# A change to a kernel

A Trainium2 kernel in Tile. Each change is traced through the code before it is run; then its result is given, and at the end why.

## The inputs

From the reference program:

~~~python
kernel_name = 'mk_macaron_d1_jaxref_r2_d80416'
_drawn_inputs = setup_inputs
def setup_inputs(seed: int=0):
    np.random.seed(seed)
    _w = jnp.asarray
    def _L0_attn_setup():
        import jax, jax.numpy as jnp
        import numpy as np
        BSZ, T, D, N, R = (2, 1024, 1024, 16, 128)
        key = jax.random.key(seed)
        ks = jax.random.split(key, 5)
        x = jax.random.normal(ks[0], (BSZ, T, D), dtype=jnp.float32)
        W_xproj = jax.random.normal(ks[1], (R + 2 * N, D), dtype=jnp.float32) * 0.02
        W_dt = jax.random.normal(ks[2], (D, R), dtype=jnp.float32) * 0.02
        b_dt = jnp.exp(jax.random.uniform(ks[3], (D,), minval=np.log(0.001), maxval=np.log(0.1)).astype(jnp.float32))
        A_log = jax.random.normal(ks[4], (D, N), dtype=jnp.float32) * 0.01
        D_param = jnp.ones((D,), dtype=jnp.float32)
        return {'x': x, 'W_xproj': W_xproj, 'W_dt': W_dt, 'b_dt': b_dt, 'A_log': A_log, 'D_param': D_param}
    _L0_attn_in = _L0_attn_setup()
    def _L0_ffn_setup():
        import jax, jax.numpy as jnp
        import numpy as np
        TOPK = 4
        key = jax.random.key(seed)
        k_x, k_a, k_b, k_w, k_bias = jax.random.split(key, 5)
        b, s, h, j, a, r = (4, 1024, 1024, 1024, 64, 16)
        x = jax.random.normal(k_x, (b, s, h), dtype=jnp.float32)
        A = jax.random.normal(k_a, (a, r, h), dtype=jnp.float32) * 0.02
        B = jax.random.normal(k_b, (a, j, r), dtype=jnp.float32) * 0.02
        W = jax.random.normal(k_w, (j, h), dtype=jnp.float32) * 0.02
        bias = jax.random.normal(k_bias, (j,), dtype=jnp.float32) * 0.02
        return {'x': x, 'A': A, 'B': B, 'W': W, 'bias': bias}
    _L0_ffn_in = _L0_ffn_setup()
    _d = {'L0_attn_x': _L0_attn_in['x'], 'L0_attn_W_xproj': _L0_attn_in['W_xproj'], 'L0_attn_W_dt': _L0_attn_in['W_dt'], 'L0_attn_b_dt': _L0_attn_in['b_dt'], 'L0_attn_A_log': _L0_attn_in['A_log'], 'L0_attn_D_param': _L0_attn_in['D_param'], 'L0_ffn_A': _L0_ffn_in['A'], 'L0_ffn_B': _L0_ffn_in['B'], 'L0_ffn_W': _L0_ffn_in['W'], 'L0_ffn_bias': _L0_ffn_in['bias']}
    _x0 = _d['L0_attn_x']
    _d['L0_attn_x'] = jax.random.normal(jax.random.fold_in(jax.random.key(seed), 1), (2, 2048, 1024), dtype=_x0.dtype)
    del _x0
    return _d
def setup_inputs(seed=0):
    import zlib
    import numpy as np
    out = dict(_drawn_inputs(seed))
    spreads = {'L0_attn_D_param': (1.0, 0.2)}
    factors = {'L0_attn_b_dt': 5.578, 'L0_attn_A_log': 8.0, 'L0_ffn_A': 3.11, 'L0_ffn_bias': 3.66}
    for name, (base, spread) in spreads.items():
        noise = np.random.default_rng([zlib.crc32(name.encode()), seed]).standard_normal(out[name].shape)
        drawn = base * np.exp(spread * noise) if base else spread * noise
        out[name] = jnp.asarray(drawn.astype(out[name].dtype))
    for name, factor in factors.items():
        out[name] = (out[name] * factor).astype(out[name].dtype)
    return out
~~~

## The kernel

This version passes the check below. Lines that stand in the diff are not repeated here, as marked.

~~~python
from contextlib import ExitStack
import concourse.bass as bass
import concourse.tile as tile
from concourse import mybir
from concourse.masks import make_identity
from concourse._compat import with_exitstack
FP = mybir.dt.float32
AF = mybir.ActivationFunctionType
# ... lines 9 to 19 stand in the diff
def macaron_kernel(
    ctx: ExitStack,
    tc: tile.TileContext,
    x: bass.AP,
    wx_t: bass.AP,
    wdt_t: bass.AP,
    b_dt: bass.AP,
    a_log: bass.AP,
    d_param: bass.AP,
    ffn_a_t: bass.AP,
    ffn_b_t: bass.AP,
    ffn_w_t: bass.AP,
    ffn_bias: bass.AP,
    out: bass.AP,
# ... lines 34 to 40 stand in the diff
    NA = AR // RANK
# ... lines 42 to 68 stand in the diff
    for w_sb, w in ((wa, ffn_a_t), (ww, ffn_w_t), (wb, ffn_b_t)):
# ... lines 70 to 213 stand in the diff
                    lhsT=wx[:, k, m0 : m0 + m],
                    rhs=u[:, k, :],
                    start=(k == 0),
                    stop=(k == KC - 1),
# ... lines 218 to 352 stand in the diff
def kernel(
    L0_attn_x,
    L0_attn_W_xproj,
    L0_attn_W_dt,
    L0_attn_b_dt,
    L0_attn_A_log,
    L0_attn_D_param,
    L0_ffn_A,
    L0_ffn_B,
    L0_ffn_W,
    L0_ffn_bias,
):
    import numpy as np
    import concourse.bacc as bacc
# ... lines 367 to 385 stand in the diff
        arrays[f"in_{name}"] = v
        dt = mybir.dt.from_np(v.dtype)
        args.append(nc.dram_tensor(f"in_{name}", v.shape, dt, kind="ExternalInput").ap())
    args.append(nc.dram_tensor("out", L0_attn_x.shape, FP, kind="ExternalOutput").ap())
    with tile.TileContext(nc) as tc:
        macaron_kernel(tc, *args)
    result = run_bass_kernel_spmd(nc, [arrays], core_ids=[0])
    return result.results[0]["out"]
~~~

## The check

Each version is built for the chip and then run in the instruction-level simulator with its race detector on. The run must end, and the outputs must be finite and agree with the reference within bounds. A version can fail by a data race, a semaphore race, a deadlock, NaN or inf, wrong values, a read of memory that it has not written, or a refusal by the build. The simulator fills memory that was never written with NaN and refuses most reads of bytes that still belong to an earlier tile. Tile gives a tile its slot at its first write; tiles of one tag take their slots in the order in which the code first writes them, while other ready work may be reordered; a deadlock over slots is found when the kernel is built.

## Change 1, to the kernel above

~~~diff
--- before.py
+++ after.py
@@ -9,11 +9,15 @@
 ALU = mybir.AluOpType
 AX = mybir.AxisListType
 PSUM = bass.MemoryType.PSUM
+DRAM = bass.MemoryType.DRAM
 P = 128
 TC = 256
 NT = TC // P
 EPS = 1e-5
 TOPK = 4
+LO = 4
+HI = 4
+DB = P // LO
 PADS = (-1.0, -2.0, -3.0, -4.0)
 CHOSEN = -5.0
 @with_exitstack
@@ -34,7 +38,7 @@
 ):
     nc = tc.nc
     BSZ, T, D = x.shape
-    N = a_log.shape[1]
+    N = LO * HI
     R = wdt_t.shape[0]
     AR = ffn_a_t.shape[1]
     RANK = 16
@@ -42,27 +46,33 @@
     KC = D // P
     HC = KC // 2
     HD = D // 2
-    assert R == P and AR == D and T % TC == 0 and N == 16
+    NJ = P // DB
+    assert R == P and AR == D and T % TC == 0 and a_log.shape == (P, KC * NJ * HI)
     const = ctx.enter_context(tc.tile_pool(name="const", bufs=1))
-    xpool = ctx.enter_context(tc.tile_pool(name="xpool", bufs=3))
+    xpool = ctx.enter_context(tc.tile_pool(name="xpool", bufs=7))
     scr = ctx.enter_context(tc.tile_pool(name="scr", bufs=4))
-    tpool = ctx.enter_context(tc.tile_pool(name="tpool", bufs=3))
-    seq = ctx.enter_context(tc.tile_pool(name="seq", bufs=1))
-    scan = ctx.enter_context(tc.tile_pool(name="scan", bufs=2))
-    small = ctx.enter_context(tc.tile_pool(name="small", bufs=3))
-    ps_v = ctx.enter_context(tc.tile_pool(name="ps_v", bufs=1, space=PSUM))
-    ps_o = ctx.enter_context(tc.tile_pool(name="ps_o", bufs=1, space=PSUM))
-    ps_t = ctx.enter_context(tc.tile_pool(name="ps_t", bufs=2, space=PSUM))
-    ps_h = ctx.enter_context(tc.tile_pool(name="ps_h", bufs=2, space=PSUM))
+    lhs = ctx.enter_context(tc.tile_pool(name="lhs", bufs=2))
+    one = ctx.enter_context(tc.tile_pool(name="one", bufs=1))
+    rep = ctx.enter_context(tc.tile_pool(name="rep", bufs=3))
+    scan = ctx.enter_context(tc.tile_pool(name="scan", bufs=3))
+    small = ctx.enter_context(tc.tile_pool(name="small", bufs=2))
+    ps_f = ctx.enter_context(tc.tile_pool(name="ps_f", bufs=4, space=PSUM))
+    ps_a = ctx.enter_context(tc.tile_pool(name="ps_a", bufs=2, space=PSUM))
+    ps_t = ctx.enter_context(tc.tile_pool(name="ps_t", bufs=1, space=PSUM))
+    ps_y = ctx.enter_context(tc.tile_pool(name="ps_y", bufs=1, space=PSUM))
+    dram = ctx.enter_context(tc.tile_pool(name="dram", bufs=2, space=DRAM))
     chunks = [(b, t) for b in range(BSZ) for t in range(0, T, TC)]
-    def load_chunk(c):
+    NCH = len(chunks)
+    xts = {}
+    def load_rows(c, i):
         b, t = chunks[c]
-        xt = xpool.tile([P, NT, D], FP, tag="x", name=f"x_{c}")
-        nc.sync.dma_start(out=xt, in_=x[b, t : t + TC, :].rearrange("(i p) d -> p i d", p=P))
-        return xt
+        xt = xpool.tile([P, D], FP, tag="x", name=f"x_{c}_{i}")
+        nc.sync.dma_start(out=xt, in_=x[b, t + i * P : t + (i + 1) * P, :])
+        xts[c, i] = xt
     ident = const.tile([P, P], FP, name="ident")
     make_identity(nc, ident)
-    xt_first = load_chunk(0)
+    for i in range(NT):
+        load_rows(0, i)
     wa = const.tile([P, KC, AR], FP, name="wa")
     ww = const.tile([P, KC, D], FP, name="ww")
     wb = const.tile([P, KC, D], FP, name="wb")
@@ -70,144 +80,224 @@
         for k in range(KC):
             eng = nc.scalar if k % 2 else nc.sync
             eng.dma_start(out=w_sb[:, k, :], in_=w[k * P : (k + 1) * P, :])
+    half_bias = const.tile([P, D], FP, name="half_bias")
+    nc.sync.dma_start(out=half_bias, in_=ffn_bias.unsqueeze(0).to_broadcast([P, D]))
+    nc.gpsimd.tensor_scalar_mul(half_bias, half_bias, 0.5)
     wx = const.tile([P, KC, R + 2 * N], FP, name="wx")
     nc.sync.dma_start(out=wx, in_=wx_t.rearrange("(k p) r -> p k r", p=P))
     wdt = const.tile([P, D], FP, name="wdt")
-    nc.scalar.dma_start(out=wdt, in_=wdt_t)
+    nc.sync.dma_start(out=wdt, in_=wdt_t)
     bdt = const.tile([P, KC], FP, name="bdt")
     nc.sync.dma_start(out=bdt, in_=b_dt.rearrange("(k p) -> p k", p=P))
     d_bc = const.tile([P, D], FP, name="d_bc")
     nc.sync.dma_start(out=d_bc, in_=d_param.unsqueeze(0).to_broadcast([P, D]))
-    half_bias = const.tile([P, D], FP, name="half_bias")
-    nc.sync.dma_start(out=half_bias, in_=ffn_bias.unsqueeze(0).to_broadcast([P, D]))
-    nc.gpsimd.tensor_scalar_mul(half_bias, half_bias, 0.5)
-    a_neg = const.tile([P, KC, N], FP, name="a_neg")
-    nc.sync.dma_start(out=a_neg, in_=a_log.rearrange("(k p) n -> p k n", p=P))
+    a_neg = const.tile([P, KC, NJ, HI], FP, name="a_neg")
+    nc.sync.dma_start(out=a_neg.rearrange("p q j h -> p (q j h)"), in_=a_log)
     nc.scalar.activation(a_neg, a_neg, AF.Exp)
     nc.vector.tensor_scalar_mul(a_neg, a_neg, -1.0)
+    summer = const.tile([P, DB], FP, name="summer")
+    nc.vector.tensor_reduce(
+        summer, ident.rearrange("p (m l) -> p m l", l=LO), AX.X, ALU.add
+    )
     pads = const.tile([P, len(PADS)], FP, name="pads")
     for j, v in enumerate(PADS):
         nc.gpsimd.memset(pads[:, j : j + 1], v)
-    state = const.tile([P, KC, N], FP, name="state")
+    NORMS = 2
+    norms_of = []
+    for j in range(NORMS):
+        norms = const.tile([P, NA + len(PADS)], FP, name=f"norms_{j}")
+        nc.gpsimd.tensor_copy(norms[:, NA:], pads)
+        norms_of.append(norms)
+    state = const.tile([P, KC, NJ, HI], FP, name="state")
     def layernorm(xt, tag):
-        mv = small.tile([P, NT, 2], FP, tag="mv", name=f"mv_{tag}")
+        stats = small.tile([P, 2, 6], FP, tag="stats", name=f"stats_{tag}")
+        for s in range(2):
+            nc.vector.bn_stats(stats[:, s, :], xt[:, s * HD : (s + 1) * HD])
+        mv = small.tile([P, 2], FP, tag="mv", name=f"mv_{tag}")
+        nc.vector.bn_aggr(mv, stats)
+        ve = small.tile([P, 1], FP, tag="ve", name=f"ve_{tag}")
+        nc.vector.tensor_scalar_add(ve, mv[:, 1:2], EPS)
+        r = small.tile([P, 1], FP, tag="r", name=f"r_{tag}")
+        nc.vector.tensor_scalar(r, ve, -0.5, None, ALU.pow)
+        q = small.tile([P, 1], FP, tag="q", name=f"q_{tag}")
+        nc.vector.tensor_scalar(q, r, r, ve, ALU.mult, ALU.mult)
+        nc.vector.tensor_scalar(q, q, -0.5, 1.5, ALU.mult, ALU.add)
+        nc.vector.tensor_scalar(r, r, q, None, ALU.mult)
+        s = small.tile([P, 1], FP, tag="s", name=f"s_{tag}")
+        nc.vector.tensor_scalar(s, mv[:, 0:1], r, -1.0, ALU.mult, ALU.mult)
+        return r, s
+    def normalized(xt, tag):
+        r, s = layernorm(xt, tag)
+        xn = scr.tile([P, D], FP, tag="scr", name=f"xn_{tag}")
+        nc.scalar.activation(xn, xt, AF.Identity, bias=s, scale=r)
+        return xn
+    def transpose_half(src, dst, g, tag):
+        pt = ps_t.tile([P, HC, P], FP, tag="pt", name=f"pt_{tag}_{g}")
+        for k in range(HC):
+            c0 = (g * HC + k) * P
+            nc.tensor.transpose(pt[:, k, :], src[:, c0 : c0 + P], ident)
+        nc.scalar.copy(dst[:, g * HC : (g + 1) * HC, :], pt)
+    y_done = set()
+    f_done = set()
+    seen = [0]
+    class Tile:
+        def __init__(self, kind, c, i):
+            self.kind, self.c, self.i = kind, c, i
+            self.tag = f"{kind}{c}_{i}"
+            self.started = self.turned = False
+        def ready(self):
+            return self.kind == "f" or self.c in y_done
+        def start(self):
+            if self.started:
+                return
+            self.started = True
+            if self.kind == "f" and (self.c, self.i) not in xts:
+                load_rows(self.c, self.i)
+            xt = xts[self.c, self.i]
+            self.xn = normalized(xt, self.tag)
+            self.xnt = lhs.tile([P, KC, P], FP, tag="xnt", name=f"xnt_{self.tag}")
+            nc.gpsimd.tensor_add(xt, xt, half_bias)
+            self.turns = 0
+        def turn(self):
+            if self.turns < 2:
+                transpose_half(self.xn, self.xnt, self.turns, f"xn_{self.tag}")
+                self.turns += 1
+        def products(self, ps, lhsT, w, start, stop):
+            for h in range(2):
+                for k in range(KC):
+                    nc.tensor.matmul(
+                        ps[h],
+                        lhsT=lhsT[:, k, :],
+                        rhs=w[:, k, h * HD : (h + 1) * HD],
+                        start=start and k == 0,
+                        stop=stop and k == KC - 1,
+                    )
+                    if k % 4 == 3:
+                        yield
+        def square(self, h):
+            if h == 0:
+                self.g = scr.tile([P, AR], FP, tag="scr", name=f"g_{self.tag}")
+            nc.scalar.activation(self.g[:, h * HD : (h + 1) * HD], self.pv[h], AF.Square)
+        def choose(self):
+            norms = norms_of[seen[0] % NORMS]
+            seen[0] += 1
+            nc.vector.tensor_reduce(
+                norms[:, :NA], self.g.rearrange("p (a r) -> p a r", r=RANK), AX.X, ALU.add
+            )
+            top = small.tile([P, 8], FP, tag="top", name=f"top_{self.tag}")
+            nc.vector.max(top, norms[:, :NA])
+            nc.vector.tensor_copy(top[:, TOPK:], pads)
+            self.routes = small.tile(
+                [P, NA + len(PADS)], FP, tag="routes", name=f"routes_{self.tag}"
+            )
+            nc.vector.match_replace(
+                out=self.routes, in_to_replace=top, in_values=norms, imm_value=CHOSEN
+            )
+            nc.vector.tensor_scalar(
+                self.routes, self.routes, CHOSEN, 1.0 / TOPK, ALU.is_equal, ALU.mult
+            )
+        def routed(self):
+            for h in range(2):
+                na = NA // 2
+                nc.vector.tensor_mul(
+                    self.g[:, h * HD : (h + 1) * HD].rearrange("p (a r) -> p a r", r=RANK),
+                    self.pv[h].rearrange("p (a r) -> p a r", r=RANK),
+                    self.routes[:, h * na : (h + 1) * na].unsqueeze(2).to_broadcast([P, na, RANK]),
+                )
+        def summed(self):
+            g = self.g.rearrange("p (a r) -> p a r", r=RANK)
+            v = small.tile([P, RANK], FP, tag="v", name=f"v_{self.tag}")
+            nc.vector.tensor_reduce(v, g.rearrange("p a r -> p r a"), AX.X, ALU.add)
+            nc.gpsimd.tensor_mul(
+                g,
+                self.routes[:, :NA].unsqueeze(2).to_broadcast([P, NA, RANK]),
+                v.unsqueeze(1).to_broadcast([P, NA, RANK]),
+            )
+        def turn_g(self, h):
+            if h == 0:
+                self.gt = one.tile([P, KC, P], FP, tag="gt", name=f"gt_{self.tag}")
+            transpose_half(self.g, self.gt, h, f"g_{self.tag}")
+        def close(self, h):
+            xt = xts[self.c, self.i]
+            cols = slice(h * HD, (h + 1) * HD)
+            nc.vector.scalar_tensor_tensor(
+                xt[:, cols], self.po[h], 0.5, xt[:, cols], ALU.mult, ALU.add
+            )
+            if h == 1:
+                if self.kind == "f":
+                    f_done.add((self.c, self.i))
+                else:
+                    b, t = chunks[self.c]
+                    t += self.i * P
+                    nc.sync.dma_start(out=out[b, t : t + P, :], in_=xt)
+    def ffn_stream(tiles):
+        last = None
+        for n, t in enumerate(tiles):
+            nxt = tiles[n + 1] if n + 1 < len(tiles) else None
+            while not t.ready():
+                yield None
+            t.start()
+            while t.turns < 2:
+                t.turn()
+            t.pv = [ps_f.tile([P, HD], FP, tag="ff", name=f"pv_{t.tag}_{h}") for h in range(2)]
+            for m, _ in enumerate(t.products(t.pv, t.xnt, wa, True, True)):
+                if m in (1, 2) and last:
+                    last.turn_g(m - 1)
+                if m == 2:
+                    t.square(0)
+                yield m in (0, 3)
+            if last:
+                for m, _ in enumerate(last.products(last.po, last.gt, wb, False, True)):
+                    if m == 0:
+                        t.square(1)
+                        if nxt and nxt.ready():
+                            nxt.start()
+                    if m == 1:
+                        t.choose()
+                    if m == 2:
+                        t.routed()
+                        last.close(0)
+                    if m == 3:
+                        t.summed()
+                    yield True
+                last.close(1)
+            else:
+                t.square(1)
+                t.choose()
+                t.routed()
+                t.summed()
+            t.po = [ps_f.tile([P, HD], FP, tag="ff", name=f"po_{t.tag}_{h}") for h in range(2)]
+            for m, _ in enumerate(t.products(t.po, t.xnt, ww, True, False)):
+                if m in (1, 2) and nxt and nxt.ready():
+                    nxt.start()
+                    nxt.turn()
+                yield m in (0, 3)
+            last = t
+        for h in range(2):
+            last.turn_g(h)
+        for m, _ in enumerate(last.products(last.po, last.gt, wb, False, True)):
+            if m == 2:
+                last.close(0)
+            yield True
+        last.close(1)
+    ready = {}
+    def prepare(c):
+        u = one.tile([P, KC, TC], FP, tag="u", name=f"u_{c}")
         for i in range(NT):
-            stats = small.tile([P, 2, 6], FP, tag="stats", name=f"stats_{tag}_{i}")
-            for s in range(2):
-                nc.vector.bn_stats(stats[:, s, :], xt[:, i, s * HD : (s + 1) * HD])
-            nc.vector.bn_aggr(mv[:, i, :], stats)
-        ve = small.tile([P, NT], FP, tag="ve", name=f"ve_{tag}")
-        nc.vector.tensor_scalar_add(ve, mv[:, :, 1], EPS)
-        r = small.tile([P, NT], FP, tag="r", name=f"r_{tag}")
-        nc.scalar.activation(r, ve, AF.Sqrt)
-        nc.vector.reciprocal(r, r)
-        q = small.tile([P, NT], FP, tag="q", name=f"q_{tag}")
-        nc.vector.tensor_mul(q, r, r)
-        nc.vector.tensor_mul(q, q, ve)
-        nc.vector.tensor_scalar(q, q, -0.5, 1.5, ALU.mult, ALU.add)
-        nc.vector.tensor_mul(r, r, q)
-        def rows(i):
-            xn = scr.tile([P, D], FP, tag="scr", name=f"xn_{tag}_{i}")
-            nc.vector.tensor_scalar(
-                xn, xt[:, i, :], mv[:, i, 0:1], r[:, i : i + 1], ALU.subtract, ALU.mult
-            )
-            return xn
-        return rows
-    def transposed(src, dst, tag):
-        for g in range(2):
-            pt = ps_t.tile([P, HC, P], FP, tag="pt", name=f"pt_{tag}_{g}")
-            for k in range(HC):
-                c0 = (g * HC + k) * P
-                nc.tensor.transpose(pt[:, k, :], src[:, c0 : c0 + P], ident)
-            nc.scalar.copy(dst[:, g * HC : (g + 1) * HC, :], pt)
-    def ffn(xt, tag):
-        rows = layernorm(xt, tag)
-        yield
-        for i in range(NT):
-            t = f"{tag}_{i}"
-            xn = rows(i)
-            xnt = tpool.tile([P, KC, P], FP, tag="lhs", name=f"xnt_{t}")
-            transposed(xn, xnt, f"xn_{t}")
-            nc.gpsimd.tensor_add(xt[:, i, :], xt[:, i, :], half_bias)
+            while (c, i) not in f_done:
+                yield
+            xt = xts[c, i]
+            xn = normalized(xt, f"s{c}_{i}")
             yield
-            pv = ps_v.tile([P, AR], FP, tag="pv", name=f"pv_{t}")
-            for k in range(KC):
-                for h in range(2):
-                    nc.tensor.matmul(
-                        pv[:, h * HD : (h + 1) * HD],
-                        lhsT=xnt[:, k, :],
-                        rhs=wa[:, k, h * HD : (h + 1) * HD],
-                        start=(k == 0),
-                        stop=(k == KC - 1),
-                    )
-                if k % 2:
-                    yield
-            sq = scr.tile([P, AR], FP, tag="scr", name=f"sq_{t}")
-            nc.scalar.activation(sq, pv, AF.Square)
-            norms = small.tile([P, NA + len(PADS)], FP, tag="norms", name=f"norms_{t}")
-            nc.vector.tensor_reduce(
-                norms[:, :NA], sq.rearrange("p (a r) -> p a r", r=RANK), AX.X, ALU.add
-            )
-            top = small.tile([P, 8], FP, tag="top", name=f"top_{t}")
-            nc.vector.max(top, norms[:, :NA])
-            nc.gpsimd.tensor_copy(norms[:, NA:], pads)
-            nc.vector.tensor_copy(top[:, TOPK:], pads)
-            routes = small.tile([P, NA + len(PADS)], FP, tag="routes", name=f"routes_{t}")
-            nc.vector.match_replace(
-                out=routes, in_to_replace=top, in_values=norms, imm_value=CHOSEN
-            )
-            nc.vector.tensor_scalar(
-                routes, routes, CHOSEN, 1.0 / TOPK, ALU.is_equal, ALU.mult
-            )
-            routes_bc = routes[:, :NA].unsqueeze(2).to_broadcast([P, NA, RANK])
-            g = scr.tile([P, NA, RANK], FP, tag="scr", name=f"g_{t}")
-            nc.vector.tensor_mul(g, pv.rearrange("p (a r) -> p a r", r=RANK), routes_bc)
-            v = small.tile([P, RANK], FP, tag="v", name=f"v_{t}")
-            nc.vector.tensor_reduce(v, g.rearrange("p a r -> p r a"), AX.X, ALU.add)
-            nc.vector.tensor_mul(g, routes_bc, v.unsqueeze(1).to_broadcast([P, NA, RANK]))
-            po = ps_o.tile([P, D], FP, tag="po", name=f"po_{t}")
-            for k in range(KC):
-                for h in range(2):
-                    nc.tensor.matmul(
-                        po[:, h * HD : (h + 1) * HD],
-                        lhsT=xnt[:, k, :],
-                        rhs=ww[:, k, h * HD : (h + 1) * HD],
-                        start=(k == 0),
-                        stop=False,
-                    )
-                if k % 2:
-                    yield
-            gt = tpool.tile([P, KC, P], FP, tag="lhs", name=f"gt_{t}")
-            transposed(g.rearrange("p a r -> p (a r)"), gt, f"g_{t}")
-            yield
-            for k in range(KC):
-                for h in range(2):
-                    nc.tensor.matmul(
-                        po[:, h * HD : (h + 1) * HD],
-                        lhsT=gt[:, k, :],
-                        rhs=wb[:, k, h * HD : (h + 1) * HD],
-                        start=False,
-                        stop=(k == KC - 1),
-                    )
-                if k % 2:
-                    yield
-            nc.vector.scalar_tensor_tensor(
-                xt[:, i, :], po, 0.5, xt[:, i, :], ALU.mult, ALU.add
-            )
-    def ssm(xt, tag):
-        rows = layernorm(xt, tag)
-        yield
-        u = seq.tile([P, KC, TC], FP, tag="u", name=f"u_{tag}")
-        for i in range(NT):
-            xn = rows(i)
-            transposed(xn, u[:, :, i * P : (i + 1) * P], f"u_{tag}_{i}")
+            for g in range(2):
+                transpose_half(xn, u[:, :, i * P : (i + 1) * P], g, f"u_{c}_{i}")
+                yield
             nc.gpsimd.tensor_mul(xn, xn, d_bc)
-            nc.gpsimd.tensor_add(xt[:, i, :], xt[:, i, :], xn)
-            yield
-        dr = seq.tile([P, TC], FP, tag="dr", name=f"dr_{tag}")
-        bt = seq.tile([N, TC], FP, tag="bt", name=f"bt_{tag}")
-        for dst, m0, m in ((dr, 0, R), (bt, R, N)):
-            pp = ps_t.tile([P, TC], FP, tag="pt", name=f"pp_{tag}_{m0}")
+            nc.gpsimd.tensor_add(xt, xt, xn)
+        dr = one.tile([P, TC], FP, tag="dr", name=f"dr_{c}")
+        bc = one.tile([2 * N, TC], FP, tag="bc", name=f"bc_{c}")
+        for dst, m0, m in ((dr, 0, R), (bc, R, 2 * N)):
+            pp = ps_t.tile([P, TC], FP, tag="pt", name=f"pp_{c}_{m0}")
             for k in range(KC):
                 nc.tensor.matmul(
                     pp[:m, :],
@@ -218,135 +308,182 @@
                 )
             nc.scalar.copy(dst, pp[:m, :])
             yield
-        cm = small.tile([P, NT, N], FP, tag="cm", name=f"cm_{tag}")
-        for i in range(NT):
-            pp = ps_t.tile([P, N], FP, tag="pt", name=f"pc_{tag}_{i}")
-            for k in range(KC):
-                nc.tensor.matmul(
-                    pp,
-                    lhsT=u[:, k, i * P : (i + 1) * P],
-                    rhs=wx[:, k, R + N : R + 2 * N],
-                    start=(k == 0),
-                    stop=(k == KC - 1),
-                )
-            nc.scalar.copy(cm[:, i, :], pp)
-        yield
-        delta = seq.tile([P, KC, TC], FP, tag="delta", name=f"delta_{tag}")
+        bc_d = dram.tile([2 * N, TC], FP, tag="bc_d", name=f"bcd_{c}")
+        nc.sync.dma_start(out=bc_d, in_=bc)
+        du_d = dram.tile([D, 2, TC], FP, tag="du_d", name=f"du_{c}")
         for g in range(2):
-            e = scr.tile([P, HC, TC], FP, tag="scr", name=f"e_{tag}_{g}")
-            for k in range(HC):
-                kc = g * HC + k
-                pz = ps_t.tile([P, TC], FP, tag="pt", name=f"pz_{tag}_{kc}")
-                nc.tensor.matmul(
-                    pz, lhsT=wdt[:, kc * P : (kc + 1) * P], rhs=dr, start=True, stop=True
-                )
-                nc.scalar.activation(e[:, k, :], pz, AF.Abs, bias=bdt[:, kc : kc + 1])
-                nc.vector.tensor_scalar(
-                    delta[:, kc, :], pz, bdt[:, kc : kc + 1], 0.0, ALU.add, ALU.max
-                )
-            dg = delta[:, g * HC : (g + 1) * HC, :]
-            ug = u[:, g * HC : (g + 1) * HC, :]
+            dg = one.tile([P, HC, TC], FP, tag="delta", name=f"delta_{c}_{g}")
+            e = scr.tile([P, HC, TC], FP, tag="scr", name=f"e_{c}_{g}")
+            for k2 in range(HC // 2):
+                pz = ps_t.tile([P, 2, TC], FP, tag="pt", name=f"pz_{c}_{g}_{k2}")
+                for k in range(2):
+                    kc = g * HC + 2 * k2 + k
+                    nc.tensor.matmul(
+                        pz[:, k, :], lhsT=wdt[:, kc * P : (kc + 1) * P], rhs=dr, start=True, stop=True
+                    )
+                for k in range(2):
+                    kk = 2 * k2 + k
+                    bias = bdt[:, g * HC + kk : g * HC + kk + 1]
+                    nc.scalar.activation(e[:, kk, :], pz[:, k, :], AF.Abs, bias=bias)
+                    nc.scalar.activation(dg[:, kk, :], pz[:, k, :], AF.Relu, bias=bias)
+                yield
             nc.scalar.activation(e, e, AF.Exp, scale=-1.0)
-            ln = scr.tile([P, HC, TC], FP, tag="scr", name=f"ln_{tag}_{g}")
+            ln = scr.tile([P, HC, TC], FP, tag="scr", name=f"ln_{c}_{g}")
             nc.scalar.activation(ln, e, AF.Ln, bias=1.0)
-            w = scr.tile([P, HC, TC], FP, tag="scr", name=f"w_{tag}_{g}")
+            w = scr.tile([P, HC, TC], FP, tag="scr", name=f"w_{c}_{g}")
             nc.vector.tensor_scalar(w, e, 1.0, -1.0, ALU.add, ALU.add)
             nc.vector.tensor_sub(w, e, w)
+            yield
             nc.vector.tensor_add(ln, ln, w)
             nc.vector.tensor_add(dg, dg, ln)
+            ug = u[:, g * HC : (g + 1) * HC, :]
             nc.vector.tensor_mul(ug, ug, dg)
+            rows = du_d[g * HD : (g + 1) * HD, :, :].rearrange("(k p) s t -> p s k t", p=P)
+            nc.sync.dma_start(out=rows[:, 0, :, :], in_=dg)
+            nc.sync.dma_start(out=rows[:, 1, :, :], in_=ug)
             yield
-        def add_states(n, g, h):
-            for i in range(NT):
-                ph = ps_h.tile([P, HC, P], FP, tag="ph", name=f"ph_{tag}_{n}_{g}_{i}")
-                for k in range(HC):
-                    nc.tensor.transpose(
-                        ph[:, k, :], h[:, k, i * P : (i + 1) * P], ident
+        ready[c] = (bc_d, du_d)
+    def scans(c):
+        bc_d, du_d = ready.pop(c)
+        b_rep = one.tile([P, HI, TC], FP, tag="b_rep", name=f"b_rep_{c}")
+        c_rep = one.tile([P, HI, TC], FP, tag="c_rep", name=f"c_rep_{c}")
+        for dst, n0 in ((b_rep, 0), (c_rep, N)):
+            rows = bc_d[n0 : n0 + N, :].rearrange("(l h) t -> l (h t)", l=LO)
+            nc.sync.dma_start(
+                out=dst.rearrange("p h t -> p (h t)"),
+                in_=rows.unsqueeze(0).to_broadcast([DB, LO, HI * TC]),
+            )
+        steps = [(q, h) for q in range(KC) for h in range(HI)]
+        reps, das, hs = {}, {}, {}
+        ys = {}
+        def fetch(q):
+            pair = []
+            for jj in range(2):
+                r = rep.tile([P, 2, 2, TC], FP, tag="du", name=f"rep_{c}_{q}_{jj}")
+                for j in range(2):
+                    d0 = q * P + (2 * jj + j) * DB
+                    rows = du_d[d0 : d0 + DB, :, :].rearrange("d s t -> d (s t)")
+                    nc.sync.dma_start(
+                        out=r[:, j, :, :].rearrange("p s t -> p (s t)"),
+                        in_=rows.unsqueeze(1).to_broadcast([DB, LO, 2 * TC]),
                     )
-                acc = xt[:, i, g * HD : (g + 1) * HD]
-                nc.vector.scalar_tensor_tensor(
-                    acc,
-                    ph.rearrange("p k d -> p (k d)"),
-                    cm[:, i, n : n + 1],
-                    acc,
+                pair.append(r)
+            reps[q] = pair
+        def begin(n):
+            q, hi = steps[n]
+            if hi == 0:
+                fetch(q)
+            h = scan.tile([P, NJ, TC], FP, tag="h", name=f"h_{c}_{q}_{hi}")
+            hs[n] = h
+            b_bc = b_rep[:, hi, :].unsqueeze(1).to_broadcast([P, 2, TC])
+            for jj in range(2):
+                nc.vector.tensor_mul(h[:, 2 * jj : 2 * jj + 2, :], reps[q][jj][:, :, 1, :], b_bc)
+            das[n] = []
+            for jj in range(2):
+                da = ps_a.tile([P, 2, TC], FP, tag="da", name=f"da_{c}_{q}_{hi}_{jj}")
+                for j in range(2):
+                    nc.scalar.activation(
+                        da[:, j, :],
+                        reps[q][jj][:, j, 0, :],
+                        AF.Exp,
+                        scale=a_neg[:, q, 2 * jj + j, hi : hi + 1],
+                    )
+                das[n].append(da)
+        def middle(n):
+            q, hi = steps[n]
+            h = hs[n]
+            for j in range(NJ):
+                nc.vector.tensor_tensor_scan(
+                    h[:, j, :],
+                    das[n][j // 2][:, j % 2, :],
+                    h[:, j, :],
+                    state[:, q, j, hi : hi + 1],
                     ALU.mult,
                     ALU.add,
                 )
-        late = None
-        for n in range(N):
-            pb = ps_t.tile([P, TC], FP, tag="pt", name=f"pb_{tag}_{n}")
-            nc.tensor.matmul(
-                pb,
-                lhsT=ident[:N, n : n + 1].to_broadcast([N, P]),
-                rhs=bt,
-                start=True,
-                stop=True,
-            )
-            bb = small.tile([P, TC], FP, tag="bb", name=f"bb_{tag}_{n}")
-            nc.scalar.copy(bb, pb)
-            for g in range(2):
-                t = f"{tag}_{n}_{g}"
-                da = scan.tile([P, HC, TC], FP, tag="da", name=f"da_{t}")
-                h = scan.tile([P, HC, TC], FP, tag="h", name=f"h_{t}")
-                nc.vector.tensor_mul(
-                    h,
-                    u[:, g * HC : (g + 1) * HC, :],
-                    bb.unsqueeze(1).to_broadcast([P, HC, TC]),
+            nc.gpsimd.tensor_copy(state[:, q, :, hi : hi + 1], h[:, :, TC - 1 : TC])
+            nc.gpsimd.tensor_mul(
+                h, h, c_rep[:, hi, :].unsqueeze(1).to_broadcast([P, NJ, TC])
+            )
+        def end(n):
+            q, hi = steps[n]
+            if n % (2 * HI) == 0:
+                ys[q // 2] = ps_y.tile([P, 2, TC], FP, tag="y", name=f"y_{c}_{q // 2}")
+            y = ys[q // 2]
+            for j in range(NJ):
+                nc.tensor.matmul(
+                    y[j * DB : (j + 1) * DB, q % 2, :],
+                    lhsT=summer,
+                    rhs=hs[n][:, j, :],
+                    start=(hi == 0),
+                    stop=(hi == HI - 1),
                 )
-                for k in range(HC):
-                    kc = g * HC + k
-                    nc.scalar.activation(
-                        da[:, k, :], delta[:, kc, :], AF.Exp, scale=a_neg[:, kc, n : n + 1]
+            if n % (2 * HI) == 2 * HI - 1:
+                ysb = one.tile([P, 2, TC], FP, tag="ysb", name=f"ysb_{c}_{q // 2}")
+                nc.scalar.copy(ysb, y)
+                ys[q // 2] = ysb
+        def add(q2):
+            pt = ps_t.tile([P, NT, 2, P], FP, tag="pt", name=f"py_{c}_{q2}")
+            for i in range(NT):
+                for qq in range(2):
+                    nc.tensor.transpose(
+                        pt[:, i, qq, :], ys[q2][:, qq, i * P : (i + 1) * P], ident
                     )
-                    nc.vector.tensor_tensor_scan(
-                        h[:, k, :],
-                        da[:, k, :],
-                        h[:, k, :],
-                        state[:, kc, n : n + 1],
-                        ALU.mult,
-                        ALU.add,
-                    )
-                nc.gpsimd.tensor_copy(
-                    state[:, g * HC : (g + 1) * HC, n : n + 1], h[:, :, TC - 1 : TC]
-                )
-                if late:
-                    add_states(*late)
-                late = (n, g, h)
-                yield
-        add_states(*late)
+            for i in range(NT):
+                cols = xts[c, i][:, 2 * q2 * P : (2 * q2 + 2) * P]
+                nc.vector.tensor_add(cols, pt[:, i, :, :].rearrange("p q d -> p (q d)"), cols)
+        begin(0)
+        for n in range(len(steps)):
+            if n + 1 < len(steps):
+                begin(n + 1)
+            middle(n)
+            yield
+            if n:
+                end(n - 1)
+            if n % (2 * HI) == 2 and n > 2:
+                add(n // (2 * HI) - 1)
+        end(len(steps) - 1)
         yield
-    def store_chunk(c, xt):
+        add(KC // 2 - 1)
+        y_done.add(c)
+    order = [("f", 0), ("f", 1), ("f", 2)]
+    for c in range(NCH):
+        order.append(("g", c))
+        if c + 3 < NCH:
+            order.append(("f", c + 3))
+    stream = ffn_stream([Tile(kind, c, i) for kind, c in order for i in range(NT)])
+    done = object()
+    ctx.enter_context(tc.manual_schedule())
+    def advance(prep):
+        may = next(stream, done)
+        if may in (None, done):
+            return False
+        if may and prep is not None:
+            next(prep, None)
+        return True
+    while (0, NT - 1) not in f_done:
+        advance(None)
+    prep = prepare(0)
+    while 0 not in ready:
+        advance(prep)
+        next(prep, None)
+    for c in range(NCH):
         b, t = chunks[c]
-        nc.sync.dma_start(
-            out=out[b, t : t + TC, :].rearrange("(i p) d -> p i d", p=P), in_=xt
-        )
-    def beside(c):
-        if c:
-            yield from ffn(xts[c - 1], f"g{c - 1}")
-            store_chunk(c - 1, xts[c - 1])
-        if c + 1 < len(chunks):
-            xts[c + 1] = load_chunk(c + 1)
-            yield from ffn(xts[c + 1], f"f{c + 1}")
-    def weave(main, side, per_step):
-        due = 0.0
-        for _ in main:
-            due += per_step
-            while due >= 1.0:
-                next(side, None)
-                due -= 1.0
-        for _ in side:
-            pass
-    xts = {0: xt_first}
-    for _ in ffn(xts[0], "f0"):
-        pass
-    for c, (b, t) in enumerate(chunks):
         if t == 0:
             nc.gpsimd.memset(state, 0.0)
-        weave(ssm(xts[c], f"s{c}"), beside(c), 1.5)
-    last = len(chunks) - 1
-    for _ in ffn(xts[last], f"g{last}"):
+        prep = prepare(c + 1) if c + 1 < NCH else None
+        blocks = 20 if c == 0 else 48 if c + 2 < NCH else 24
+        due = 0.0
+        for _ in scans(c):
+            due += blocks / 33
+            while due >= 1.0:
+                advance(prep)
+                due -= 1.0
+        while prep is not None and c + 1 not in ready:
+            advance(prep)
+            next(prep, None)
+    while next(stream, done) is not done:
         pass
-    store_chunk(last, xts[last])
 _INS = [
     "x", "wx_t", "wdt_t", "b_dt", "a_log", "d_param", "ffn_a_t", "ffn_b_t", "ffn_w_t", "ffn_bias",
 ]
@@ -367,19 +504,22 @@
     from concourse.bass_utils import run_bass_kernel_spmd
     a, r, h = L0_ffn_A.shape
     j = L0_ffn_B.shape[1]
+    a_log = np.reshape(L0_attn_A_log, (h // DB, DB, LO, HI))
     laid = {
         "x": L0_attn_x,
         "wx_t": np.transpose(L0_attn_W_xproj),
         "wdt_t": np.transpose(L0_attn_W_dt),
         "b_dt": L0_attn_b_dt,
-        "a_log": L0_attn_A_log,
+        "a_log": np.reshape(np.transpose(a_log, (1, 2, 0, 3)), (P, h // DB * HI)),
         "d_param": L0_attn_D_param,
         "ffn_a_t": np.transpose(np.reshape(L0_ffn_A, (a * r, h))),
         "ffn_b_t": np.reshape(np.transpose(L0_ffn_B, (0, 2, 1)), (a * r, j)),
         "ffn_w_t": np.transpose(L0_ffn_W),
         "ffn_bias": L0_ffn_bias,
     }
-    nc = bacc.Bacc("TRN2", target_bir_lowering=False, num_devices=1)
+    nc = bacc.Bacc(
+        "TRN2", target_bir_lowering=False, num_devices=1, dynamic_dma_scratch_size=1024
+    )
     arrays, args = {}, []
     for name in _INS:
         v = np.ascontiguousarray(laid[name])
~~~

### Trace

1. The hunks, in order.
 - Header: adds `DRAM`, `LO = 4`, `HI = 4`, `DB = 32`. `N` becomes 16 and `NJ` 4.
 - Pools: `xpool` 7, `lhs` 2, `one` 1, `rep` 3, `scan` 3, `small` 2. PSUM `ps_f` 4, `ps_a` 2, `ps_t` 1, `ps_y` 1. A DRAM pool of 2.
 - Constants: `a_neg` relaid, `summer`, and two fixed `norms` tiles.
 - `layernorm` uses `pow`.
 - The FFN becomes `Tile` plus `ffn_stream`.
 - The SSM becomes `prepare` and `scans`, with states spread over partitions and a DRAM bounce.
 - The driver enters `tc.manual_schedule()`.
 - The host relays `a_log` and sets `dynamic_dma_scratch_size=1024`.

2. SBUF bytes per partition.
 - Const: three weights 98304; `half_bias`, `wdt`, `d_bc` 12288; `wx` 5120; `ident` 512; `a_neg` 512; `state` 512; `summer` 128; `bdt` 32; `pads` 16; `norms` 544. Sum 117968.
 - `xpool` 28672, `scr` 16384, `lhs` 8192.
 - `one`: gt 4096, u 8192, dr 1024, bc 1024, delta 4096, b_rep 4096, c_rep 4096, ysb 2048. Sum 28672.
 - `rep` 12288, `scan` 12288, `small` about 1216 with padding.
 - The total is about 225700. The Trainium skill's SBUF page gives 224 KiB = 229376 active. Less 1024 of scratch, 228352 remain, so it fits by about 2.6 KB. With the usual 16 KiB of scratch it would not fit. No DMA is issued from gpsimd in the printed code, so the small ring is not pressed.

3. PSUM. The sum 4+2+1+1 = 8 banks is exact.

4. Does one `start` clear another open group?
 - `po` opens with ww (`start and k == 0`) and continues with wb (`False, True`). Each half owns a bank, so nothing else clears it.
 - In `y`, quadrant j holds column halves q%2 = 0 and 1. The second half starts at hi=0 of the odd q, after `stop` of the even q. Clearing bits leaves the data, by the Trainium skill's PSUM page.
 - The output starts at partitions 0, 32, 64, 96 with 32 columns of `summer`, which is legal.
 - The two `pz` groups are each one matmul.

5. Layout.
 - Host `a_log` (h//32, 32, 4, 4) transposed (1,2,0,3) gives partition d*4+lo and column (q*4+j)*4+hi. This matches `a_neg[:, q, j, hi]`.
 - `b_rep` uses "(l h) t -> l (h t)", so partition d*4+l holds n = 4l+h, the same n as `a_log`.
 - `rows.unsqueeze(1).to_broadcast([DB, LO, ...])` puts channel d on partitions 4d..4d+3.
 - `summer[p, m]` is 1 for p//4 == m, so y row j*32+m is channel q*128+j*32+m.
 - `add` writes columns 256*q2 to 256*q2+255. All agree.

6. Values. `tensor_scalar(r, ve, -0.5, None, ALU.pow)` plus one Newton step gives 1/sqrt. The bias s = -mean*r matches `Identity(scale*x+bias)`. `Relu` plus log1p(exp(-|z|)) is softplus, with the earlier correction kept. `prepare` reads `u` for dr and bc before `tensor_mul(ug, ug, dg)`. `xt` gains xn*D in `prepare` and C·h in `add`. The sum is the same.

7. Operands. `tensor_tensor_scan` takes `da` from PSUM and h from SBUF, one PSUM tensor. `routed`, `close` and `add` also read one each. The gpsimd operations touch only SBUF. Exp into PSUM is fp32.

8. Slots of h, rep and x.
 - At n, `begin(n+1)` writes h[n+1] while n and n-1 live. `end(n-2)` came at trip n-1. Three suffice.
 - `fetch(q+1)` comes after every reader of reps[q], since the last of them stand in `begin(4q+3)`. Three suffice.
 - x: f0 to f2 take six and x_3_0 the seventh. x_3_1 starts in f3_0's body, after g0_0 was stored in g0_1's body.
 - `ff`: pv of t stands beside po of last, four. po of t follows `last.close(1)`.

9. Slots of `da`. `begin(0)` takes both slots. `begin(1)` writes two more before `middle(0)` is written. Does this hang? The ACT Exp waits for DVE scans of step 0. Those scans need da[0] and h[0], already made, and the preceding DVE multiplies for h[1] do not read da[1]. With separate engine queues no cycle closes here.

10. Slots of `scr` (4).
 - The first prepare begins at the W0 point (first ww yield) of tile f1_0. Each loop trip does `advance(prep)` and `next(prep)`.
 - prepare's 1st to 8th steps end at the third pv yield of f1_1. Steps 9 and 10 (e) fall at the fourth.
 - At the first wb yield `nxt.start()` has written xn_f2_0 and g_f1_1 is live. Step 11 writes ln, then w. Live: g, xn, e, ln, and w asks for a fifth.
 - e is freed only by `tensor_sub(w, e, w)` and ln by `tensor_add(dg, dg, ln)` after it, so w waits for xn's transposes, written later at ww trips 1 and 2.

11. Does that wait close a cycle? The transposes stand after ww of f1_1, whose po slots need `routed` on DVE, written after w. If DVE keeps strict source order, it stops at w and a cycle closes. If ready work may pass a tile waiting for its slot, routed, close, ww and the transposes proceed. No scr tile first written after w is needed for them, and xn then frees its slot. The deciding rule is the order under `tc.manual_schedule()`, which no printed line defines. The check's text allows other ready work to be reordered.

12. Driver. `y_done` gates g(c). f(c+1) closes before `prepare(c+1)` needs it: f3 closes in g1_0's body, allowed since y_done(1) precedes scans(2). A `None` from the stream ends that `advance`, and the last loop runs with every y done. ysb of q2 is read by `add` at n = 10, 18, 26, before the copies at 16, 24 and the last one. `y` is copied before its successor. State moves by gpsimd copy before h is overwritten by the c_rep multiply, and the accesses are to tiles that Tile orders.

13. Weighing. Space, banks, layout, operands and flags close. The riskiest new access is w in `prepare`, a fifth scr tile in source order. It is closed by reordering ready work, through `nxt.turn()` releasing xn. Strict order would give a deadlock at build. The other counts close, so the forecast leans to a pass, with the deadlock as the main alternative.

Verdict before the run: it passes the check (chance of passing: 66 in 100).

### Result

The version deadlocked.

~~~text
DeadlockException: Deadlock detected!
Tile w_0_0_667 (needed by I-668, InstTensorScalarPtr from kernel.py::334) is waiting for a slot of tag 'scr' of pool 'scr' (bufs=4); all of that tag's slots are held by e_0_0_623, g_f1_1_603, ln_0_0_665, xn_f2_0_660.
Tile pz_0_1_1_695 (needed by I-696, InstMatmult from kernel.py::321) is waiting for a slot of tag 'pt' of pool 'ps_t' (bufs=1); all of that tag's slots are held by pz_0_1_0_688.
If the tiles on a line above must be live at the same time, raise bufs= for their tag or give some of them another tag.
  line 530, in kernel: with tile.TileContext(nc) as tc:
~~~

## Trying a fix

Step 10 found this fault: `w_0_0_667` is its fifth `scr` tile, beside holders `e_0_0_623`, `g_f1_1_603`, `ln_0_0_665` and `xn_f2_0_660` at bufs=4. Step 11's strict-order branch applies. `pz_0_1_1_695` waits downstream on `pz_0_1_0_688`. The repair can drop one live tile.

~~~diff
--- before.py
+++ after.py
@@ -331,10 +331,9 @@
             ln = scr.tile([P, HC, TC], FP, tag="scr", name=f"ln_{c}_{g}")
             nc.scalar.activation(ln, e, AF.Ln, bias=1.0)
-            w = scr.tile([P, HC, TC], FP, tag="scr", name=f"w_{c}_{g}")
-            nc.vector.tensor_scalar(w, e, 1.0, -1.0, ALU.add, ALU.add)
-            nc.vector.tensor_sub(w, e, w)
+            nc.vector.tensor_add(dg, dg, ln)
+            nc.vector.tensor_scalar(ln, e, 1.0, -1.0, ALU.add, ALU.add)
+            nc.vector.tensor_sub(e, e, ln)
             yield
-            nc.vector.tensor_add(ln, ln, w)
-            nc.vector.tensor_add(dg, dg, ln)
+            nc.vector.tensor_add(dg, dg, e)
             ug = u[:, g * HC : (g + 1) * HC, :]
             nc.vector.tensor_mul(ug, ug, dg)
~~~

`prepare` now holds at most `e` and `ln`, and the stream at most one `g` and one `xn`: four tiles for four slots, with no space added. For negative z, `dg` is zero before `ln` is added, so the small correction survives; for positive z the sum only rounds differently. The remaining risk is a fault that the deadlock hid, such as a race or another slot; the counts of the other tags close. Chance of passing: 83 in 100.

The patched version was refused by the build.

~~~text
DOES NOT COMPILE: (TensorScalarPtr: I-166)Source Kernel "kernel:"File "kernel.py",line 121 [INTERNAL_ERROR] [NCC_IXCG864] ISA check failed
 6# 0x000056348F22D59B in bin/walrus_driver
[cut]
~~~

### A second try, on top of the first

The first fault is gone: no deadlock is reported, and a refusal that it hid now shows. The message, cut at its end, names `TensorScalarPtr` I-166 at line 121, with an ISA check failed. Counting from the hunk header `+80`, line 121 is `nc.vector.tensor_scalar(r, ve, -0.5, None, ALU.pow)`; the same count puts `w` at 334, as the deadlock message did. Its operands are ordinary fp32 `[P, 1]` tiles, and a one-operation `tensor_scalar` with `None` already stands further down with `mult`, so `pow` is the likely offender. Step 6 checked only its value. A repair can supply the starting value of 1/sqrt(ve) without `pow`; the passing kernel's `Sqrt` and `reciprocal` do, and the Newton lines stay. No other printed line uses `pow`.

~~~diff
--- before.py
+++ after.py
@@ -119,5 +119,6 @@
         nc.vector.tensor_scalar_add(ve, mv[:, 1:2], EPS)
         r = small.tile([P, 1], FP, tag="r", name=f"r_{tag}")
-        nc.vector.tensor_scalar(r, ve, -0.5, None, ALU.pow)
+        nc.scalar.activation(r, ve, AF.Sqrt)
+        nc.vector.reciprocal(r, r)
         q = small.tile([P, 1], FP, tag="q", name=f"q_{tag}")
         nc.vector.tensor_scalar(q, r, r, ve, ALU.mult, ALU.mult)
~~~

Both instructions passed in the kernel before the change, and no tile is added. DVE now waits for ACT inside `layernorm`. The one place where ACT waits ahead for DVE is the `da` writes of `begin(n + 1)`; `middle(n)` follows with no yield, so no `layernorm` falls between and no cycle closes. The chief risk is a further refusal, race or wrong value behind this one. Chance of passing: 80 in 100.

The patched version passed the check.

The last run confirms the cure: `scr` closes at four slots, and the refusal goes with line 121 alone. It leaves the behaviour on a chip open, since the patched version was built but not run on a chip. "Step 11's strict-order branch applies" is false as the deciding point: the cycle closes with reordering too. Nor does `pz_0_1_1_695` wait "downstream": its wait for the `pt` slot is a link of the cycle itself, and step 10 had found only the `scr` side. The patch gives up a `layernorm` free of ACT: DVE again waits for `Sqrt`.

## Why change 1 failed

The deciding rule comes from the check's text: tiles of one tag are first written in code order. The wait for `w` closes through a second tag, "pt", which has one slot.

At the wb trip after the one that writes `w`, `prepare` writes the two `pz` tiles of group 1. The first is read by Abs into `e_0_1`, an `scr` tile behind `w`, so it keeps the pt slot and the second waits. The transposes that would release the FFN's `xn` and `g` come later in pt order. These middle links are derived from the code, and reordering cannot open them.

Before the change, `ssm` had no yield between `e` and the last use of `w`, so its three tiles met at most the FFN's `g`: four.

The second fault is separate: the build refuses this `tensor_scalar` with `ALU.pow`. Replacing that line alone removed the refusal.

On a chip. The build stops while the instructions are being ordered, so no program exists and nothing reaches a chip.

The trace in hindsight. Step 11 went wrong. It let reordering release xn: "No scr tile first written after w is needed for them, and xn then frees its slot." The `scr` order and the po slots were weighed, the pt order was not. Step 3 had counted `ps_t` as a single bank, and no step walked pt.

Carrying step 10's count one wb trip further shows it: prepare's steps 11 and 12 fall at the first wb yield, 13 and 14 at the second, before the ww trips that call `nxt.turn()`.

Step 11 also made the unprinted order under `manual_schedule()` decisive, which it is not. Step 13's claim that reordering closes the risk falls with it, and its "The other counts close" was said with pt never walked.

Step 6 checked the value of `pow`, and step 7 checked where operands lie; neither asked whether the build accepts that operation there, and the deadlock hid the refusal. The space sum of step 2 recounts correctly.

To carry over. When interleaved generators share a small tag, and the release of a full tag runs through a second tag, list both tags' first writes in code order and follow each holder's last reader through both before letting reordering close the wait.
